# Linear attention with depthwise convolution and a gated feed-forward layer

A Trainium2 kernel in raw Bass, and a series of changes to it. Each change is traced through the code, then its result is given.

The kernel walks over `NB` batches of `CB` = 2 chunks of 512 tokens, and each engine runs its own `step` function, ordered against the others by semaphores. Tokens are normalised, split into float16 high and low parts and transposed; the tensor engine then projects keys, values and queries, and `accumulate` sums key-value products per group of 32 channels in PSUM bank `STATE`. The vector engine masks these sums into `state` and `key_sums`; `denominators` and `numerators` apply them to `q_sb`, and `put_y` adds the convolution held in `local`. The gated feed-forward layer (`gate_up`, `hidden`, `down`) is interleaved with the attention of the previous batch, and `output` joins both branches. The semaphores also pass the eight PSUM banks between the tensor engine, which writes them, and the scalar and vector engines, which read them.

## The inputs

The reference program's inputs, by name, type and shape:

~~~text
L0_attn_x: float32 [8, 1024, 256]
L0_attn_Wq: float32 [256, 256]
L0_attn_Wk: float32 [256, 256]
L0_attn_Wv: float32 [256, 256]
L0_attn_Wp: float32 [256, 256]
L0_attn_bp: float32 [256]
L0_attn_conv_w: float32 [256, 3]
L0_attn_conv_b: float32 [256]
L0_ffn_w_gate: int32 [768, 256]
L0_ffn_w_up: int32 [768, 256]
L0_ffn_w_down: int32 [256, 768]
~~~

## The kernel

This version passes the check below. Parts that the changes do not touch are left out, as marked.

~~~python
from contextlib import ExitStack
import concourse.bass as bass
from concourse import mybir
ALU = mybir.AluOpType
ACT = mybir.ActivationFunctionType
AX = mybir.AxisListType
F32 = mybir.dt.float32
F16 = mybir.dt.float16
I32 = mybir.dt.int32
P = 128
CHUNK = 512
TILES = CHUNK // P
PAIR = 2 * P
BANK = 512
HEADS = 16
EPS = 1e-5
FFN_SCALE = 1.0 / 127.0
EXPONENT = 0x7F800000
EXACT_INT = 2048.0
X_UP = 2.0 ** 10
W_UP = 2.0 ** 14
H_DOWN = 2.0 ** -20
TINY = 2.0 ** -96
WARM_UP = 14
D_BY_ACT = 4
X_SPLIT = 4
FIRST_X_SPLIT = 3
Y_SPLIT = (2, 3)
Y_PROJECT = 4
def build(nc, x, wqT, wkT, wvT, wpT, bp, conv_w, conv_b, wgT, wuT, wdT, out):
    NB, S, D = x.shape
    HID = wgT.shape[1]
    KT = D // P
    J = HID // P
    HPB = HEADS // KT
    HD = D // HEADS
    CB = S // CHUNK
    GROUP = 32
    G = P // GROUP
    DEN_TOKENS = CHUNK // 2
    VW = GROUP + 1
# ... lines 42 to 44 left out
    def at(b, c, per_step, k):
        return b * (CB * per_step) + (c * per_step + k)
    def side_of(b):
        return 1 if isinstance(b, int) and b == NB - 1 else 0
    with ExitStack() as ctx:
        def sb(name, shape, dt=F32):
            return ctx.enter_context(nc.sbuf_tensor(name, shape, dt))
        def sem(name):
            return ctx.enter_context(nc.semaphore(name))
# ... lines 54 to 60 left out
        u_w = [sb(f"u_w{h}", [P, KT, HID], F16) for h in "hl"]
        d_w = [sb(f"d_w{h}", [P, J, D], F16) for h in "hl"]
        cw_raw = sb("cw_raw", [P, KT, 3])
        cb_raw = sb("cb_raw", [P, KT])
        cw = sb("cw", [P, KT, 3])
        cb = sb("cb", [P, KT])
        bp_sb = sb("bp_sb", [P, D])
        ident = sb("ident", [P, P])
        head_mask = sb("head_mask", [P, P])
        group_mask = sb("group_mask", [P, GROUP])
        half = sb("half", [P, TILES])
        GROUPS = [["k", "v", "q"], ["g", "u"], ["d", "cw", "cb", "p"]]
        COL = {n: i for i, n in enumerate(sum(GROUPS, []))}
        maxima = sb("maxima", [P, len(COL)])
        over_all = sb("over_all", [P, len(COL)])
        group_max = sb("group_max", [len(COL), len(GROUPS)])
        spread = sb("spread", [len(COL), len(GROUPS), len(COL)])
        ones = sb("ones", [len(COL), P])
        power = sb("power", [P, len(COL)])
# ... lines 80 to 83 left out
        def col(of, name):
            return of[:, COL[name]:COL[name] + 1]
        def group(of, g):
            return of[:, COL[GROUPS[g][0]]:COL[GROUPS[g][-1]] + 1]
# ... lines 88 to 105 left out
        tap_part = [t[:, :, :, :].rearrange("p a b d -> p a (b d)") for t in (k_exp, k_relu)]
        k_sb = sb("k_sb", [P, TILES, D])
        v_sb = sb("v_sb", [P, TILES, KT * G, VW])
        q_neg = sb("q_neg", [P, KT, CHUNK])
        q_exp = sb("q_exp", [P, KT, CHUNK])
        q_relu = sb("q_relu", [P, KT, CHUNK])
        q_sb = sb("q_sb", [P, CB, KT, CHUNK])
        first_acc = sb("first_acc", [P, KT, VW])
        whole_acc = sb("whole_acc", [P, KT, VW])
        state = sb("state", [P, 2, KT, GROUP])
        key_sums = sb("key_sums", [P, 2, KT, GROUP])
        den = sb("den", [P, DEN_TOKENS])
        rden = sb("rden", [P, CB, DEN_TOKENS])
        over_den = sb("over_den", [P, CB, KT, CHUNK])
        first_q_relu = over_den[:, 1, :, :]
        local = sb("local", [P, KT, S])
        y = sb("y", [P, KT, CHUNK])
        yh = sb("yh", [P, KT, CHUNK], F16)
        yl = sb("yl", [P, KT, CHUNK], F16)
        act_g = sb("act_g", [P, 2, CHUNK])
        hid = sb("hid", [P, 2, CHUNK])
        hh = sb("hh", [P, J, CHUNK], F16)
        hl = sb("hl", [P, J, CHUNK], F16)
        res = sb("res", [P, CB, TILES, D])
        out_sb = sb("out_sb", [P, CB, TILES, D])
        ps = ctx.enter_context(nc.psum_tensor("ps", [P, 8, BANK], F32))
        def gate_bank(j):
            return 2 * ((j + 1) % 2)
        STATE = 6
        DEN = 7
        NUM = [4, 5]
        MAX_BANK = [7, STATE, 7]
        SPREAD_COL = 2 * P
        FIRST_TURNED = [6, 5]
        FIRST_Q = 4
        WP = [4, 5]
        DOWN = [gate_bank(J - 2), 7]
        LAST_DEN = [STATE, 7]
        LAST_NUM = [[6, 7], [2, 3]]
        LAST_WP = [[0, 1], [6, 7]]
        LAST_DOWN = [4, 5]
        def halves(bank):
            return ps[:, bank, :].rearrange("p (k n) -> p k n", k=2)
        w_in = {n: sem(f"w{n}_loaded") for n in ["q", "k", "v", "p", "g", "u", "d"]}
        small_in = sem("small_loaded")
        consts = sem("consts_made")
        ones_made = sem("ones_made")
        maxed = [sem(f"group{g}_maxed") for g in range(len(GROUPS))]
        max_turned = [sem(f"group{g}_max_turned") for g in range(len(GROUPS))]
# ... lines 155 to 172 left out
        rstd_ready, xn_ready = sem("rstd_ready"), sem("xn_ready")
        bias_in, sums_due, norms_due = sem("bias_loaded"), sem("sums_due"), sem("norms_due")
        xb_filled = [sem(f"xb{c}_filled") for c in range(CB)]
        xb_summed = [sem(f"xb{c}_summed") for c in range(CB)]
        xn_h_ready, xn_l_ready = sem("xn_h_ready"), sem("xn_l_ready")
        turns_due = sem("turns_due")
        xh_turned, xl_turned, xT_ready = sem("xh_turned"), sem("xl_turned"), sem("xT_ready")
        kv_done, k_parts, v_ready, k_ready = sem("kv_done"), sem("k_parts"), sem("v_ready"), sem("k_ready")
        acc_done, state_ready = sem("acc_done"), sem("state_ready")
        acc_kept, mask_made = sem("acc_kept"), sem("mask_made")
        q_done, q_parts, q_ready = sem("q_done"), sem("q_parts"), sem("q_ready")
        k_flipped, q_flipped, q_read = sem("k_flipped"), sem("q_flipped"), sem("q_read")
        den_done, den_kept, den_inv = sem("den_done"), sem("den_kept"), sem("den_inv")
        den_spread = [sem(f"den{c}_spread") for c in range(CB)]
        q_divided, num_due, num_done = sem("q_divided"), sem("num_due"), sem("num_done")
        y_ready, yh_ready, yl_ready = sem("y_ready"), sem("yh_ready"), sem("yl_ready")
        wp_done, out_ready = sem("wp_done"), sem("out_ready")
        gu_done, silu_ready, hid_ready = sem("gu_done"), sem("silu_ready"), sem("hid_ready")
        hh_ready, hl_ready, down_done, res_ready = sem("hh_ready"), sem("hl_ready"), sem("down_done"), sem("res_ready")
        tap_scaled = sem("tap_scaled")
        mid_tap, left_tap, conv_done = sem("mid_tap"), sem("left_tap"), sem("conv_done")
        block = ctx.enter_context(nc.Block())
        def run(eng, step):
            step(0, 0, False, True)
# ... lines 197 to 205 left out
        def _(sp):
            def load_weights(n, w, raw):
                sp.dma_start(raw, w.rearrange("(k p) n -> p k n", p=P)).then_inc(w_in[n], 16)
            def ffn_rows(n, w):
                return ffn_raw[n][:, :].rearrange("p (k n) -> p k n", n=w.shape[1])
            def turn(b, c, pairs, slot):
                for tokens, channels, ready, turned in pairs:
                    sp.wait_ge(ready, at(b, c, 2, 0))
                    sp.sem_inc(turns_due, 1)
                    sp.dma_start_transpose(slot(channels).rearrange("p i k t -> p (i k) t"),
                                           tokens[:, :, :].rearrange("p i d -> p (i d)")).then_inc(turned, 16)
            def turn_x(b, c):
                turn(b, c, [(xn_h, xh, xn_h_ready, xh_turned), (xn_l, xl, xn_l_ready, xl_turned)],
                     lambda channels: channels[:, c, :, :, :])
            sp.dma_start(x_in[:, 0, 0:2, :], x_v[0][:, 0:2, :]).then_inc(first_x[0], 16)
            def load_query_weights():
                src = wqT.rearrange("(k p) n -> p k n", p=P)
                for to, start, n in ((0, 0, P), (P, 2 * P - GROUP, GROUP), (P + GROUP, P, P - GROUP)):
                    sp.dma_start(w_raw["q"][:, :, to:to + n], src[:, :, start:start + n]).then_inc(w_in["q"], 16)
            load_query_weights()
            load_weights("g", wgT, ffn_rows("g", wgT))
            load_weights("u", wuT, ffn_rows("u", wuT))
            sp.dma_start(x_in[:, 1, :, :], x_v[1]).then_inc(x_loaded[1], 16)
            load_weights("d", wdT, ffn_rows("d", wdT))
            load_weights("p", wpT, w_raw["p"][:, :, :])
            sp.dma_start(cw_raw[:, :, :], conv_w.rearrange("(k p) t -> p k t", p=P)).then_inc(small_in, 16)
            sp.dma_start(cb_raw[:, :], conv_b.rearrange("(k p) -> p k", p=P),
                         allow_slow_non_contiguous=True).then_inc(small_in, 16)
            sp.dma_start(bp_sb[:, :], bp.rearrange("(o n) -> o n", o=1).broadcast_to([P, D])).then_inc(bias_in, 16)
            def fill_bias(c):
                sp.dma_start(xb[:, c, :, :],
                             bp_sb[:, :].unsqueeze(1).broadcast_to([P, TILES, D])).then_inc(xb_filled[c], 16)
            sp.wait_ge(bias_in, 16)
            for c in range(CB):
                fill_bias(c)
            def spread_den(b, c):
                sp.wait_ge(den_inv, at(b, c, 1, 1))
                for k in range(KT):
                    for h in range(2):
# ... lines 245 to 248 left out
            def store(b, c):
                sp.wait_ge(out_ready, at(b, c, 2, 2))
                sp.dma_start(out_v[b * CB + c], out_sb[:, c, :, :]).then_inc(out_stored[c], 16)
            def store_pair(b, c, p):
                tiles = slice(2 * p, 2 * p + 2)
                sp.wait_ge(out_ready, at(b, c, 2, p + 1))
                sp.dma_start(out_v[b * CB + c][:, tiles, :], out_sb[:, c, tiles, :]).then_inc(out_stored[c], 16)
            def step(b, c, attend, ahead):
                if attend:
                    spread_den(b - 1, c)
                if not ahead:
                    spread_den(b, 0)
                    spread_den(b, 1)
                if not (isinstance(b, int) and b == NB - 1):
                    sp.wait_ge(xn_ready, at(b, c, 2, 2))
                    if isinstance(b, int) and b == 0 and c == 0:
                        sp.wait_ge(first_normed, 1)
                    sp.dma_start(x_in[:, c, :, :], x_v[CB * b + (c + CB)]).then_inc(x_loaded[c], 16)
                if ahead:
                    turn_x(*((b, 1) if c == 0 else (b + 1, 0)))
                if attend:
                    store(b - 1, c)
                if not (isinstance(b, int) and b == NB - 1):
                    sp.wait_ge(res_ready, at(b, c, 2, 2))
                    fill_bias(c)
# ... lines 274 to 282 left out
            def add_x(b, c):
                pool.wait_ge(xb_filled[c], b * 16 + 16)
                pool.sem_inc(sums_due, 1)
                pool.dma_start(xb[:, c, :, :], x_v[CB * b + c], accum_op=ALU.add).then_inc(xb_summed[c], 16)
            def normalise(c, i):
                return nc.gpsimd.tensor_scalar(xn[:, i, :], x_in[:, c, i, :], neg_mean[:, c, i:i + 1],
                                               rstd[:, c, i:i + 1], ALU.add, ALU.mult)
# ... lines 290 to 361 left out
            def first_keys(p):
                pool.wait_ge(k_parts, p + 1)
                nc.gpsimd.tensor_tensor(k_sb[:, 2 * p:2 * p + 2, :], k_exp[:, p, :, :], k_relu[:, p, :, :],
                                        ALU.add).then_inc(k_ready, 1)
# ... lines 366 to 376 left out
            def step(b, c, attend, ahead):
                if ahead:
                    nb, ncx = (b, 1) if c == 0 else (b + 1, 0)
                    layernorm(nb, ncx)
                    if isinstance(b, int) and b == 0 and c == 0:
                        first_keys(1)
                        for p in range(2):
                            if p == 1:
                                pool.wait_ge(max_spread[2], 1)
                                pool.sem_inc(norms_due, 1)
                            pool.wait_ge(xn_h_ready, p + 1)
                            tiles = slice(2 * p, 2 * p + 2)
                            nc.gpsimd.tensor_tensor(xn_l[:, tiles, :], xn[:, tiles, :], xn_h[:, tiles, :],
                                                    ALU.subtract).then_inc(xn_l_ready, 1)
                        pool.wait_ge(scaled[2], 1)
                        pool.sem_inc(norms_due, 1)
                        nc.gpsimd.tensor_scalar(d_w[0][:, D_BY_ACT:J, :],
                                                ffn_raw["d"][:, D_BY_ACT * D:J * D].rearrange("p (k n) -> p k n", n=D),
                                                col(scale_up, "d"), None, ALU.mult).then_inc(d_hi, 1)
                        add_x(0, 0)
                    add_x(nb, ncx)
                    if isinstance(b, int) and b == 0 and c == 0:
                        pool.wait_ge(kv_lo, 2)
                    put_xT(nb, ncx)
                if isinstance(b, int) and b == 0 and c == 0:
                    first_middle_taps()
# ... lines 403 to 415 left out
        def _(act):
            def x_high(b, c, pairs=(0, 1)):
                for p in pairs:
# ... lines 419 to 422 left out
                    nc.scalar.activation(xn_h[:, tiles, :], xn[:, tiles, :], ACT.Copy).then_inc(xn_h_ready, 1)
            act.dma_start(x_in[:, 0, 2:TILES, :], x_v[0][:, 2:TILES, :]).then_inc(first_x[1], 16)
            for n, w in (("k", wkT), ("v", wvT)):
                act.dma_start(w_raw[n][:, :, :], w.rearrange("(k p) n -> p k n", p=P)).then_inc(w_in[n], 16)
            nc.scalar.preload_act_table(ACT.Exp)
            def high(dst, src, name, done):
                g = [name in names for names in GROUPS].index(True)
                act.wait_ge(scaled[g], 1)
                nc.scalar.activation(dst, src, ACT.Copy, scale=col(scale_up, name)).then_inc(done, 1)
            for p in range(2):
                act.wait_ge(first_turned, p + 1)
                nc.scalar.activation(xT[:, 0, :, 1 + p * PAIR:1 + (p + 1) * PAIR], halves(FIRST_TURNED[p]),
                                     ACT.Copy).then_inc(first_xT, 1)
            act.wait_ge(first_xT, 2)
            nc.scalar.activation(xh[:, 0, :, :, :], xT[:, 0, :, 1:1 + CHUNK].rearrange("p k (i t) -> p i k t", i=TILES),
                                 ACT.Copy).then_inc(first_xh, 1)
            def middle_tap(b, c, k):
                if k == 0:
                    if isinstance(b, int) and b == 0:
                        act.wait_ge(taps_made, 2)
                    else:
                        act.wait_ge(y_ready, at(b - 1, c, 2, 2))
                nc.scalar.activation(local[:, k, c * CHUNK:(c + 1) * CHUNK], xT[:, c, k, 1:1 + CHUNK],
                                     ACT.Identity, scale=cw[:, k, 1:2], bias=cb[:, k:k + 1]).then_inc(mid_tap, 1)
            def outer_tap(side, k):
                if side == 0 and k == 0:
                    act.wait_ge(k_ready, NB * CB * 2)
                nc.scalar.activation(tap_part[side][:, k, :], xT[:, 1, k, 2 * side:2 * side + CHUNK], ACT.Copy,
                                     scale=cw[:, k, 2 * side:2 * side + 1]).then_inc(tap_scaled, 1)
            def y_high(b, c, p):
                cols = slice(p * PAIR, (p + 1) * PAIR)
                act.wait_ge(y_ready, at(b, c, 2, p + 1))
                nc.scalar.activation(yh[:, :, cols], y[:, :, cols], ACT.Copy).then_inc(yh_ready, 1)
            def step(b, c, attend, ahead):
                past = not (isinstance(b, int) and b == 0 and c == 0)
                def key_parts(p):
                    bank = 2 * p
                    act.wait_ge(kv_done, at(b, c, 2, p + 1))
                    if past:
                        act.wait_ge(k_ready, at(b, c - 1, 2, p + 1))
                    nc.scalar.activation(k_neg[:, p, :, :], ps[:, bank:bank + 2, 0:D], ACT.Relu,
                                         scale=k_flip if past else -1.0 / X_UP).then_inc(k_flipped, 1)
# ... lines 465 to 468 left out
                    if past:
                        act.wait_ge(acc_done, at(b, c - 1, 2, p + 1))
                    elif p == 0:
                        act.wait_ge(ones_made, 3)
                    for i in range(2):
                        ins = nc.scalar.activation(v_sb[:, 2 * p + i, :, 0:GROUP],
                                                   ps[:, bank + i, D:2 * D].rearrange("p (g n) -> p g n", n=GROUP),
                                                   ACT.Copy, scale=1.0 if past else col(scale_up, "v"))
                    ins.then_inc(v_ready, 1)
                    act.wait_ge(k_flipped, at(b, c, 2, p + 1))
                    nc.scalar.activation(k_exp[:, p, :, :], k_neg[:, p, :, :], ACT.Exp,
                                         scale=-1.0).then_inc(k_parts, 1)
                def query_parts():
                    act.wait_ge(q_done, at(b, c, 1, 1))
                    if past and not (isinstance(b, int) and b == 0):
                        act.wait_ge(q_ready, at(b, c - 1, 1, 1))
# ... lines 485 to 496 left out
                def hidden_high(j):
                    act.wait_ge(hid_ready, at(b, c, J, j + 1))
                    if past and j == 0:
                        act.wait_ge(down_done, at(b, c - 1, 2, 2))
                    nc.scalar.activation(hh[:, j, :], hid[:, j % 2, :], ACT.Copy).then_inc(hh_ready, 1)
# ... lines 502 to 562 left out
        def _(dve):
# ... lines 564 to 602 left out
            def scale_op(ins):
                ops[0] += 1
                ins.then_inc(small_op, 1)
                dve.wait_ge(small_op, ops[0])
            def across(g):
                n = len(GROUPS[g])
                dve.wait_ge(max_turned[g], 1)
                nc.vector.tensor_reduce(group_max[0:n, g:g + 1], ps[0:n, MAX_BANK[g], 0:P], AX.X, ALU.max).then_inc(max_found[g], 1)
                dve.wait_ge(max_found[g], 1)
                nc.vector.tensor_scalar(spread[0:n, g, 0:n], ident[0:n, 0:n], group_max[0:n, g:g + 1], None,
                                        ALU.mult).then_inc(max_spread[g], 1)
            def powers(g):
# ... lines 615 to 618 left out
                scale_op(nc.vector.tensor_scalar(pow_.bitcast(I32), group(over_all, g).bitcast(I32), EXPONENT, None,
                                                 ALU.bitwise_and))
                scale_op(nc.vector.reciprocal(up, pow_))
                scale_op(nc.vector.tensor_scalar(up, up, W_UP, None, ALU.mult))
            def maximum(n, src, dims):
                g = [n in names for names in GROUPS].index(True)
                nc.vector.tensor_reduce(col(maxima, n), src, dims, ALU.max,
                                        apply_absolute_value=True).then_inc(maxed[g], 1)
            def weight_maximum(n):
                dve.wait_ge(w_in[n], 48 if n == "q" else 16)
                if n in w_raw:
                    maximum(n, w_raw[n][:, :, :], AX.XY)
                else:
                    maximum(n, ffn_raw[n][:, :], AX.X)
            def low(dst, src, name, hi, halved, n, done):
                dve.wait_ge(halved, n)
                nc.vector.scalar_tensor_tensor(out=dst, in0=src, scalar=col(scale_up, name), in1=hi, op0=ALU.mult,
                                               op1=ALU.subtract).then_inc(done, 1)
            def ffn_blocks(n, k):
                return ffn_raw[n][:, :].rearrange("p (k n) -> p k n", k=k)
            def gate_up_high(n, w, src):
                nc.vector.tensor_scalar(w, src, col(scale_up, n), None, ALU.mult).then_inc(gate_up_hi, 1)
            def feature_scales(n, flip, down):
                nc.vector.tensor_scalar(flip, col(power, n), -1.0 / (X_UP * W_UP), None, ALU.mult)
                return nc.vector.tensor_scalar(down, col(power, n), 1.0 / (X_UP * W_UP), None, ALU.mult)
# ... lines 644 to 665 left out
            def gate_up_low_halves():
                dve.wait_ge(gate_up_seen, 1)
                with dve.If(dve.value_load(gate_up_wide[0:1, 0:1].bitcast(I32))):
                    for n, w in (("g", g_w), ("u", u_w)):
                        low(w[1][:, :, :], ffn_blocks(n, KT), n, w[0][:, :, :], gate_up_hi, 3, gate_up_lo)
            def late_maxima():
                weight_maximum("p")
                dve.wait_ge(small_in, 32)
                maximum("cw", cw_raw[:, :, :], AX.XY)
                maximum("cb", cb_raw[:, :], AX.X)
# ... lines 676 to 683 left out
            def down_low_half():
                dve.wait_ge(down_seen, 1)
                with dve.If(dve.value_load(wide[0:1, 2:3].bitcast(I32))):
                    low(d_w[1][:, :, :], ffn_blocks("d", J), "d", d_w[0][:, :, :], d_hi, 2, d_lo)
            def projection_scales():
                nc.vector.scalar_tensor_tensor(out=y_down, in0=col(power, "p"), scalar=2 * W_UP ** -2, in1=part_b,
                                               op0=ALU.mult, op1=ALU.mult)
            def attention_scales():
# ... lines 692 to 698 left out
                scale_op(nc.vector.tensor_scalar(y_up, part_c, W_UP / 2, None, ALU.mult))
                nc.vector.tensor_tensor(cb[:, :], cb_raw[:, :], y_up.broadcast_to([P, KT]), ALU.mult).then_inc(taps_made, 1)
                nc.vector.scalar_tensor_tensor(out=cw[:, :, :], in0=cw_raw[:, :, :], scalar=1.0 / X_UP,
                                               in1=y_up.unsqueeze(2).broadcast_to([P, KT, 3]), op0=ALU.mult,
# ... lines 703 to 705 left out
            def divide_one(b, c, bank):
                dve.wait_ge(den_done, at(b, c, 1, 1))
                if not (isinstance(b, int) and b == 0 and c == 0):
                    dve.wait_ge(den_inv, at(b, c, 1, 0))
                nc.vector.tensor_scalar(den[:, :], ps[:, bank, 0:DEN_TOKENS], 1e-6, None, ALU.max).then_inc(den_kept, 1)
                if not (isinstance(b, int) and b == 0):
                    dve.wait_ge(den_spread[c], b * 64)
                dve.wait_ge(den_kept, at(b, c, 1, 1))
                nc.vector.reciprocal(rden[:, c, :], den[:, :]).then_inc(den_inv, 1)
            def divide_q(b, c):
                dve.wait_ge(den_spread[c], b * 64 + 64)
                nc.vector.tensor_tensor(q_sb[:, c, :, :], q_sb[:, c, :, :], over_den[:, c, :, :],
                                        ALU.mult).then_inc(q_divided, 1)
            def put_y(b, c, p, banks):
                cols = slice(p * PAIR, (p + 1) * PAIR)
                dve.wait_ge(num_done, at(b, c, 1, 1))
                if p == 0:
                    dve.wait_ge(conv_done, at(b, c, KT, KT))
                if not (isinstance(b, int) and b == 0 and c == 0):
                    dve.wait_ge(yl_ready, at(b, c, 2, p - 1))
                    dve.wait_ge(wp_done, at(b, c, 2, p - 1))
                both = ps[:, banks[0]:banks[1] + 1, cols]
                nc.vector.scalar_tensor_tensor(out=y[:, :, cols], in0=both, scalar=attn_to_y,
                                               in1=local[:, :, c * CHUNK + p * PAIR:c * CHUNK + (p + 1) * PAIR],
                                               op0=ALU.mult, op1=ALU.add).then_inc(y_ready, 1)
            def y_low(b, c, p):
                cols = slice(p * PAIR, (p + 1) * PAIR)
                dve.wait_ge(yh_ready, at(b, c, 2, p + 1))
                nc.vector.tensor_tensor(yl[:, :, cols], y[:, :, cols], yh[:, :, cols],
                                        ALU.subtract).then_inc(yl_ready, 1)
            def output(b, c, p, banks):
                dve.wait_ge(wp_done, at(b, c, 2, p + 1))
                dve.wait_ge(res_ready, at(b, c, 2, p + 1))
                if not (isinstance(b, int) and b == 0):
                    dve.wait_ge(out_stored[c], b * 16)
                nc.vector.scalar_tensor_tensor(out=out_sb[:, c, 2 * p:2 * p + 2, :], in0=halves(banks[p]),
                                               scalar=y_down, in1=res[:, c, 2 * p:2 * p + 2, :],
                                               op0=ALU.mult, op1=ALU.add).then_inc(out_ready, 1)
            def last_output(banks):
                dve.wait_ge(wp_done, NB * CB * 2)
                dve.wait_ge(res_ready, NB * CB * 2)
                dve.wait_ge(out_stored[1], (NB - 1) * 16)
                for i in range(2):
                    nc.vector.scalar_tensor_tensor(out=out_sb[:, 1, 2 + i, :], in0=ps[:, banks[1], i * D:(i + 1) * D],
                                                   scalar=y_down, in1=res[:, 1, 2 + i, :],
                                                   op0=ALU.mult, op1=ALU.add).then_inc(out_ready, 1)
            def tap(b, c, k, side):
                done, before = (left_tap, mid_tap) if side == 0 else (conv_done, left_tap)
                dve.wait_ge(before, at(b, c, KT, k + 1))
                here = local[:, k, c * CHUNK:(c + 1) * CHUNK]
                nc.vector.scalar_tensor_tensor(out=here, in0=xT[:, c, k, side:side + CHUNK],
                                               scalar=cw[:, k, side:side + 1], in1=here,
                                               op0=ALU.mult, op1=ALU.add).then_inc(done, 1)
            def step(b, c, attend, ahead):
                past = not (isinstance(b, int) and b == 0 and c == 0)
# ... lines 761 to 763 left out
                def put_k(p):
                    dve.wait_ge(k_parts, at(b, c, 2, p + 1))
                    if past:
                        dve.wait_ge(acc_done, at(b, c - 1, 2, p + 1))
                    nc.vector.tensor_tensor(k_sb[:, 2 * p:2 * p + 2, :], k_exp[:, p, :, :], k_relu[:, p, :, :],
                                            ALU.add).then_inc(k_ready, 1)
                def relu_q():
                    dve.wait_ge(q_flipped, at(b, c, 1, 1))
# ... lines 772 to 774 left out
                    nc.vector.tensor_scalar(q_relu[:, :, :], ps[:, bank:bank + 2, :], q_down, 0.0, ALU.mult,
                                            ALU.max).then_inc(q_read, 1)
                def put_first_q():
                    dve.wait_ge(q_parts, 1)
                    dve.wait_ge(q_read, 1)
                    nc.vector.tensor_tensor(q_sb[:, 0, :, :], q_sb[:, 0, :, :], first_q_relu,
                                            ALU.add).then_inc(q_ready, 1)
                def put_q(b, c):
                    dve.wait_ge(q_parts, at(b, c, 1, 1))
                    dve.wait_ge(q_read, at(b, c, 1, 1))
                    nc.vector.tensor_tensor(q_sb[:, c, :, :], q_exp[:, :, :], q_relu[:, :, :],
                                            ALU.add).then_inc(q_ready, 1)
                def put_state():
                    dve.wait_ge(acc_done, at(b, c, 2, 2))
                    acc = ps[:, STATE, 0:KT * VW].rearrange("p (k n) -> p k n", k=KT)
                    if c == 0:
                        nc.vector.tensor_copy(first_acc[:, :, :], acc).then_inc(acc_kept, 1)
                        return
                    if isinstance(b, int) and b == 0:
                        dve.wait_ge(consts, 7)
                        dve.wait_ge(ones_made, 4)
                        nc.vector.tensor_reduce(group_mask[:, :], head_mask[:, :].rearrange("p (g n) -> p n g", n=GROUP),
                                                AX.X, ALU.max).then_inc(mask_made, 1)
                        dve.wait_ge(mask_made, 1)
                    dve.wait_ge(acc_kept, at(b, c, 1, 0))
                    nc.vector.tensor_tensor(whole_acc[:, :, :], first_acc[:, :, :], acc, ALU.add).then_inc(acc_kept, 1)
                    dve.wait_ge(acc_kept, at(b, c, 1, 1))
                    nc.vector.tensor_tensor(state[:, side_of(b), :, :], whole_acc[:, :, 0:GROUP],
                                            group_mask[:, :].unsqueeze(1).broadcast_to([P, KT, GROUP]), ALU.mult)
                    nc.vector.tensor_tensor(key_sums[:, side_of(b), :, 0:HPB],
                                            whole_acc[:, :, GROUP:VW].broadcast_to([P, KT, HPB]),
                                            head_mask[:, 0:P:HD].unsqueeze(1).broadcast_to([P, KT, HPB]),
                                            ALU.mult).then_inc(state_ready, 1)
                def hidden(j):
                    dve.wait_ge(silu_ready, at(b, c, J, j + 1))
                    if past or j >= 2:
                        dve.wait_ge(hl_ready, at(b, c, J, j - 1))
                    nc.vector.scalar_tensor_tensor(out=hid[:, j % 2, :], in0=act_g[:, j % 2, :], scalar=h_mul,
                                                   in1=ps[:, gate_bank(j) + 1, :], op0=ALU.mult,
                                                   op1=ALU.mult).then_inc(hid_ready, 1)
                def hidden_low(j):
                    dve.wait_ge(hh_ready, at(b, c, J, j + 1))
                    nc.vector.tensor_tensor(hl[:, j, :], hid[:, j % 2, :], hh[:, j, :],
                                            ALU.subtract).then_inc(hl_ready, 1)
                def put_res(p, banks):
                    dve.wait_ge(down_done, at(b, c, 2, p + 1))
                    dve.wait_ge(xb_summed[c], b * 16 + 16)
                    if attend:
                        dve.wait_ge(out_ready, at(b - 1, c, 2, p + 1))
                    nc.vector.scalar_tensor_tensor(out=res[:, c, 2 * p:2 * p + 2, :], in0=halves(banks[p]),
                                                   scalar=f_down, in1=xb[:, c, 2 * p:2 * p + 2, :],
                                                   op0=ALU.mult, op1=ALU.add).then_inc(res_ready, 1)
                if not past:
                    gate_up_scales()
# ... lines 829 to 947 left out
        def _(pe):
            def tiles_of(bank):
                return ps[:, bank, :].rearrange("p (i t) -> p i t", i=TILES)
            TERMS = [(0, 0), (1, 0), (0, 1)]
# ... lines 952 to 958 left out
            def warm(n):
                for _ in range(n):
                    nc.tensor.matmul(ps[:, 3, 0:P], ident[:, :], ident[:, :], start=True, stop=True)
# ... lines 962 to 967 left out
            def spread_maxima(g):
                n = len(GROUPS[g])
                pe.wait_ge(max_spread[g], 1)
                nc.tensor.matmul(ps[:, MAX_BANK[g], SPREAD_COL:SPREAD_COL + n], ones[0:n, :], spread[0:n, g, 0:n], start=True,
                                 stop=True).then_inc(reduced[g], 1)
# ... lines 973 to 982 left out
            def project_first(p, i, n):
                pe.wait_ge(first_xT, p + 1)
                pe.wait_ge(w_in[n], 16)
                t, half = 2 * p + i, "kv".index(n)
                for k in range(KT):
# ... lines 988 to 996 left out
                for k in range(KT):
                    for h in range(2):
                        g = (2 * k + h) * GROUP
                        ins = nc.tensor.matmul(ps[g:g + GROUP, bank, 0:DEN_TOKENS], key_sums[:, side_of(b), k, :],
                                               q_sb[:, c, k, h * DEN_TOKENS:(h + 1) * DEN_TOKENS], start=True, stop=True,
                                               tile_position=(0, g))
                ins.then_inc(den_done, 1)
            def numerators(b, c, banks):
                pe.wait_ge(q_divided, at(b, c, 1, 1))
                pe.sem_inc(num_due, 1)
                for k in range(KT):
                    for r in range(G):
                        rows, g = slice(r * GROUP, (r + 1) * GROUP), (r - k) % G * GROUP
                        ins = nc.tensor.matmul(ps[g:g + GROUP, banks[k], :], state[rows, side_of(b), k, :], q_sb[rows, c, k, :],
                                               start=True, stop=True, tile_position=(r * GROUP, g))
                ins.then_inc(num_done, 1)
            def project_y(b, c, p, banks):
                pe.wait_ge(yl_ready, at(b, c, 2, p + 1))
                for i in range(2):
                    t = slice((2 * p + i) * P, (2 * p + i + 1) * P)
                    ins = three(ps[:, banks[p], i * D:(i + 1) * D], lambda s, k: (yh, yl)[s][:, k, t],
                                lambda m, k: p_w[m][:, k, :])
                ins.then_inc(wp_done, 1)
            def step(b, c, attend, ahead):
                zero = isinstance(b, int) and b == 0
# ... lines 1022 to 1042 left out
                    ins.then_inc(kv_done, 1)
                def accumulate(p):
                    pe.wait_ge(k_ready, at(b, c, 2, p + 1))
                    pe.wait_ge(v_ready, at(b, c, 2, p + 1))
                    if p == 0 and past:
                        pe.wait_ge(acc_kept, at(b, c, 1, 0))
                    for i in (2 * p, 2 * p + 1):
                        for k in range(KT):
                            for g in range(G):
                                at_row = (g + k) % G * GROUP
                                rows = slice(at_row, at_row + GROUP)
                                ins = nc.tensor.matmul(ps[rows, STATE, k * VW:(k + 1) * VW],
                                                       k_sb[:, i, k * P + g * GROUP:k * P + (g + 1) * GROUP],
                                                       v_sb[:, i, k * G + g, :], start=(i == 0 and k == 0),
                                                       stop=(i == TILES - 1), skip_group_check=True,
                                                       tile_position=(0, at_row))
                    ins.then_inc(acc_done, 1)
                def project_q():
                    if past:
                        pe.wait_ge(v_ready, at(b, c, 2, 1))
                    else:
                        pe.wait_ge(first_xl, 1)
                        pe.wait_ge(q_hi, 1)
                        pe.wait_ge(q_lo, 1)
                    bank = 0 if past else FIRST_Q
                    for m in range(KT):
                        ins = three(tiles_of(bank + m), lambda s, k: q_w[s][:, k, m * P:(m + 1) * P],
                                    lambda s, k: x2[s][:, c, :, k, :])
                    ins.then_inc(q_done, 1)
                def gate_up(j):
                    if j == 0:
                        pe.wait_ge(v_ready, at(b, c, 2, 2))
                    elif j == 1 and not past:
                        pe.wait_ge(v_ready, 1)
                    elif j == 1:
                        pe.wait_ge(q_read, at(b, c, 1, 1))
                    else:
                        pe.wait_ge(hid_ready, at(b, c, J, j - 1))
                    for n, w in enumerate((g_w, u_w)):
                        dst = tiles_of(gate_bank(j) + n)
                        cols = slice(j * P, (j + 1) * P)
                        for k in range(KT):
                            nc.tensor.matmul(dst, w[0][:, k, cols], xh[:, c, :, k, :], start=(k == 0), stop=False)
                    with pe.If(is_wide["gate_up"]):
                        pe.wait_ge(gate_up_lo, 2)
                        for n, w in enumerate((g_w, u_w)):
                            for k in range(KT):
                                nc.tensor.matmul(tiles_of(gate_bank(j) + n), w[1][:, k, j * P:(j + 1) * P],
                                                 xh[:, c, :, k, :], start=False, stop=False)
                    for n, w in enumerate((g_w, u_w)):
                        for k in range(KT):
                            ins = nc.tensor.matmul(tiles_of(gate_bank(j) + n), w[0][:, k, j * P:(j + 1) * P],
                                                   xl[:, c, :, k, :], start=False, stop=(k == KT - 1))
                    ins.then_inc(gu_done, 1)
                def down(p, banks):
                    def both(h, w, j, start=False, stop=False):
                        for i in range(2):
                            t = slice((2 * p + i) * P, (2 * p + i + 1) * P)
                            ins = nc.tensor.matmul(ps[:, banks[p], i * D:(i + 1) * D], h[:, j, t], w[:, j, :],
                                                   start=start and i == 0, stop=stop, skip_group_check=True)
                        return ins
                    def high_half(j):
                        if p == 0:
                            pe.wait_ge(hh_ready, at(b, c, J, j + 1))
                        both(hh, d_w[0], j, start=(j == 0))
                    def low_half(j):
                        if p == 0:
                            pe.wait_ge(hl_ready, at(b, c, J, j + 1))
                        return both(hl, d_w[0], j, stop=(j == J - 1))
                    for j in range(J - 1):
                        high_half(j)
                    for j in range(J - 2):
                        low_half(j)
                    high_half(J - 1)
                    with pe.If(is_wide["down"]):
                        pe.wait_ge(d_lo, 1)
                        for j in range(J):
                            both(hh, d_w[1], j)
                    for j in range(J - 2, J):
                        ins = low_half(j)
                    ins.then_inc(down_done, 1)
# ... lines 1124 to 1185 left out
                else:
                    gate_up(2)
                    denominators(b, 0, LAST_DEN[0])
                    gate_up(3)
                    denominators(b, 1, LAST_DEN[1])
                    gate_up(4)
                    project_y(b - 1, c, 0, WP)
                    gate_up(5)
                    project_y(b - 1, c, 1, WP)
                    numerators(b, 0, LAST_NUM[0])
                    pe.wait_ge(hid_ready, at(b, c, J, J))
                    pe.wait_ge(out_ready, at(b - 1, c, 2, 1))
                    down(0, LAST_DOWN)
                    numerators(b, 1, LAST_NUM[1])
                    project_y(b, 0, 0, LAST_WP[0])
                    project_y(b, 0, 1, LAST_WP[0])
                    pe.wait_ge(out_ready, at(b - 1, c, 2, 2))
                    down(1, LAST_DOWN)
                    project_y(b, 1, 0, LAST_WP[1])
                    project_y(b, 1, 1, LAST_WP[1])
            is_wide = {}
            run(pe, step)
_T = ["L0_attn_Wq", "L0_attn_Wk", "L0_attn_Wv", "L0_attn_Wp", "L0_ffn_w_gate", "L0_ffn_w_up", "L0_ffn_w_down"]
_INS = ["L0_attn_x", "L0_attn_Wq", "L0_attn_Wk", "L0_attn_Wv", "L0_attn_Wp", "L0_attn_bp", "L0_attn_conv_w",
        "L0_attn_conv_b", "L0_ffn_w_gate", "L0_ffn_w_up", "L0_ffn_w_down"]
def kernel(**inputs):
# ... lines 1212 to 1217 left out
    for name in _INS:
# ... lines 1219 to 1221 left out
        args.append(nc.dram_tensor(f"in_{name}_dram", a.shape, _mybir.dt.from_np(a.dtype), kind="ExternalInput").ap())
    x = arrays["in_L0_attn_x_dram"]
    out = nc.dram_tensor("out_0_dram", x.shape, _mybir.dt.from_np(x.dtype), kind="ExternalOutput").ap()
# ... lines 1225 to 1228 left out
~~~

## The check

Each version is built for the chip and then run in the instruction-level simulator with its race detector on. The run must end, and the outputs must be finite and agree with the reference within bounds. A version can fail by a data race (a PSUM bank conflict among them), a semaphore race, a deadlock, NaN or inf, wrong values, a read of memory that it has not written, or a refusal by the build. The simulator fills memory that was never written with NaN and refuses most reads of bytes that still belong to an earlier tile.

## Change 1, to the kernel above

~~~diff
--- before.py
+++ after.py
@@ -67,7 +67,6 @@
         bp_sb = sb("bp_sb", [P, D])
         ident = sb("ident", [P, P])
         head_mask = sb("head_mask", [P, P])
-        group_mask = sb("group_mask", [P, GROUP])
         half = sb("half", [P, TILES])
         GROUPS = [["k", "v", "q"], ["g", "u"], ["d", "cw", "cb", "p"]]
         COL = {n: i for i, n in enumerate(sum(GROUPS, []))}
@@ -112,7 +111,7 @@
         q_sb = sb("q_sb", [P, CB, KT, CHUNK])
         first_acc = sb("first_acc", [P, KT, VW])
         whole_acc = sb("whole_acc", [P, KT, VW])
-        state = sb("state", [P, 2, KT, GROUP])
+        state = sb("state", [P, 2, KT, P])
         key_sums = sb("key_sums", [P, 2, KT, GROUP])
         den = sb("den", [P, DEN_TOKENS])
         rden = sb("rden", [P, CB, DEN_TOKENS])
@@ -179,7 +178,7 @@
         xh_turned, xl_turned, xT_ready = sem("xh_turned"), sem("xl_turned"), sem("xT_ready")
         kv_done, k_parts, v_ready, k_ready = sem("kv_done"), sem("k_parts"), sem("v_ready"), sem("k_ready")
         acc_done, state_ready = sem("acc_done"), sem("state_ready")
-        acc_kept, mask_made = sem("acc_kept"), sem("mask_made")
+        acc_kept = sem("acc_kept")
         q_done, q_parts, q_ready = sem("q_done"), sem("q_parts"), sem("q_ready")
         k_flipped, q_flipped, q_read = sem("k_flipped"), sem("q_flipped"), sem("q_read")
         den_done, den_kept, den_inv = sem("den_done"), sem("den_kept"), sem("den_inv")
@@ -218,11 +217,7 @@
                 turn(b, c, [(xn_h, xh, xn_h_ready, xh_turned), (xn_l, xl, xn_l_ready, xl_turned)],
                      lambda channels: channels[:, c, :, :, :])
             sp.dma_start(x_in[:, 0, 0:2, :], x_v[0][:, 0:2, :]).then_inc(first_x[0], 16)
-            def load_query_weights():
-                src = wqT.rearrange("(k p) n -> p k n", p=P)
-                for to, start, n in ((0, 0, P), (P, 2 * P - GROUP, GROUP), (P + GROUP, P, P - GROUP)):
-                    sp.dma_start(w_raw["q"][:, :, to:to + n], src[:, :, start:start + n]).then_inc(w_in["q"], 16)
-            load_query_weights()
+            load_weights("q", wqT, w_raw["q"][:, :, :])
             load_weights("g", wgT, ffn_rows("g", wgT))
             load_weights("u", wuT, ffn_rows("u", wuT))
             sp.dma_start(x_in[:, 1, :, :], x_v[1]).then_inc(x_loaded[1], 16)
@@ -625,7 +620,7 @@
                 nc.vector.tensor_reduce(col(maxima, n), src, dims, ALU.max,
                                         apply_absolute_value=True).then_inc(maxed[g], 1)
             def weight_maximum(n):
-                dve.wait_ge(w_in[n], 48 if n == "q" else 16)
+                dve.wait_ge(w_in[n], 16)
                 if n in w_raw:
                     maximum(n, w_raw[n][:, :, :], AX.XY)
                 else:
@@ -793,14 +788,14 @@
                     if isinstance(b, int) and b == 0:
                         dve.wait_ge(consts, 7)
                         dve.wait_ge(ones_made, 4)
-                        nc.vector.tensor_reduce(group_mask[:, :], head_mask[:, :].rearrange("p (g n) -> p n g", n=GROUP),
-                                                AX.X, ALU.max).then_inc(mask_made, 1)
-                        dve.wait_ge(mask_made, 1)
                     dve.wait_ge(acc_kept, at(b, c, 1, 0))
                     nc.vector.tensor_tensor(whole_acc[:, :, :], first_acc[:, :, :], acc, ALU.add).then_inc(acc_kept, 1)
                     dve.wait_ge(acc_kept, at(b, c, 1, 1))
-                    nc.vector.tensor_tensor(state[:, side_of(b), :, :], whole_acc[:, :, 0:GROUP],
-                                            group_mask[:, :].unsqueeze(1).broadcast_to([P, KT, GROUP]), ALU.mult)
+                    nc.vector.tensor_tensor(
+                        state[:, side_of(b), :, :].rearrange("p k (g n) -> p k g n", n=GROUP),
+                        whole_acc[:, :, 0:GROUP].unsqueeze(2).broadcast_to([P, KT, G, GROUP]),
+                        head_mask[:, :].rearrange("p (g n) -> p g n", n=GROUP).unsqueeze(1)
+                        .broadcast_to([P, KT, G, GROUP]), ALU.mult)
                     nc.vector.tensor_tensor(key_sums[:, side_of(b), :, 0:HPB],
                                             whole_acc[:, :, GROUP:VW].broadcast_to([P, KT, HPB]),
                                             head_mask[:, 0:P:HD].unsqueeze(1).broadcast_to([P, KT, HPB]),
@@ -1003,12 +998,8 @@
                 ins.then_inc(den_done, 1)
             def numerators(b, c, banks):
                 pe.wait_ge(q_divided, at(b, c, 1, 1))
-                pe.sem_inc(num_due, 1)
                 for k in range(KT):
-                    for r in range(G):
-                        rows, g = slice(r * GROUP, (r + 1) * GROUP), (r - k) % G * GROUP
-                        ins = nc.tensor.matmul(ps[g:g + GROUP, banks[k], :], state[rows, side_of(b), k, :], q_sb[rows, c, k, :],
-                                               start=True, stop=True, tile_position=(r * GROUP, g))
+                    ins = nc.tensor.matmul(ps[:, banks[k], :], state[:, side_of(b), k, :], q_sb[:, c, k, :], start=True, stop=True)
                 ins.then_inc(num_done, 1)
             def project_y(b, c, p, banks):
                 pe.wait_ge(yl_ready, at(b, c, 2, p + 1))
@@ -1049,13 +1040,12 @@
                     for i in (2 * p, 2 * p + 1):
                         for k in range(KT):
                             for g in range(G):
-                                at_row = (g + k) % G * GROUP
-                                rows = slice(at_row, at_row + GROUP)
+                                rows = slice(g * GROUP, (g + 1) * GROUP)
                                 ins = nc.tensor.matmul(ps[rows, STATE, k * VW:(k + 1) * VW],
                                                        k_sb[:, i, k * P + g * GROUP:k * P + (g + 1) * GROUP],
                                                        v_sb[:, i, k * G + g, :], start=(i == 0 and k == 0),
                                                        stop=(i == TILES - 1), skip_group_check=True,
-                                                       tile_position=(0, at_row))
+                                                       tile_position=(0, g * GROUP))
                     ins.then_inc(acc_done, 1)
                 def project_q():
                     if past:
~~~

The change makes `state` a full masked [P, P] block per channel half, loads `wqT` in its own order with one DMA, drops the row rotation in `accumulate`, and lets `numerators` issue one matmul per half. Two things are to be checked: whether `q_sb`, `whole_acc` and `head_mask` agree on the channel of every row, and whether every remaining wait on `w_in["q"]` and `num_due` can be met.

After the diff, `load_weights("q", wqT, w_raw["q"][:, :, :])` copies the columns in source order, so row p of half k of `q_sb` is channel 128k + p. `accumulate` takes key channels from `k * P + g * GROUP` and writes them at partitions 32g, so row p of `whole_acc` is also channel 128k + p, and its first 32 columns are the values of group p // 32. `state` repeats these columns in four blocks. `head_mask`, with 16 channels to a head, keeps in row p only the columns of its own head, which lie in block p // 32. The full matmul therefore puts channel j on partition j, the order in which `put_y` adds `local`.

`w_in["q"]` now receives 16 from one DMA, and `weight_maximum`, its one printed waiter, asks for 16. `num_due` loses `pe.sem_inc(num_due, 1)`, and no printed line waits on it. `mask_made` loses creation, increment and wait together, while `head_mask` stays behind `consts` 7 and `ones_made` 4. Every printed wait is met.

Verdict: it passes the check.

Result: the version passed the check.

## Change 2, to the kernel above

~~~diff
--- before.py
+++ after.py
@@ -133,7 +133,8 @@
             return 2 * ((j + 1) % 2)
         STATE = 6
         DEN = 7
-        NUM = [4, 5]
+        NUM = [4, 5, 6, 7]
+        NUM_COL = 2 * P
         MAX_BANK = [7, STATE, 7]
         SPREAD_COL = 2 * P
         FIRST_TURNED = [6, 5]
@@ -141,8 +142,8 @@
         WP = [4, 5]
         DOWN = [gate_bank(J - 2), 7]
         LAST_DEN = [STATE, 7]
-        LAST_NUM = [[6, 7], [2, 3]]
-        LAST_WP = [[0, 1], [6, 7]]
+        LAST_NUM = [[6, 7, 2, 3], [0, 1, 6, 7]]
+        LAST_WP = [[2, 3], [0, 6]]
         LAST_DOWN = [4, 5]
         def halves(bank):
             return ps[:, bank, :].rearrange("p (k n) -> p k n", k=2)
@@ -451,7 +452,7 @@
                                      scale=cw[:, k, 2 * side:2 * side + 1]).then_inc(tap_scaled, 1)
             def y_high(b, c, p):
                 cols = slice(p * PAIR, (p + 1) * PAIR)
-                act.wait_ge(y_ready, at(b, c, 2, p + 1))
+                act.wait_ge(y_ready, at(b, c, 2, 2))
                 nc.scalar.activation(yh[:, :, cols], y[:, :, cols], ACT.Copy).then_inc(yh_ready, 1)
             def step(b, c, attend, ahead):
                 past = not (isinstance(b, int) and b == 0 and c == 0)
@@ -716,18 +717,23 @@
                 dve.wait_ge(den_spread[c], b * 64 + 64)
                 nc.vector.tensor_tensor(q_sb[:, c, :, :], q_sb[:, c, :, :], over_den[:, c, :, :],
                                         ALU.mult).then_inc(q_divided, 1)
-            def put_y(b, c, p, banks):
-                cols = slice(p * PAIR, (p + 1) * PAIR)
+            def put_y(b, c, k, banks):
                 dve.wait_ge(num_done, at(b, c, 1, 1))
-                if p == 0:
-                    dve.wait_ge(conv_done, at(b, c, KT, KT))
-                if not (isinstance(b, int) and b == 0 and c == 0):
-                    dve.wait_ge(yl_ready, at(b, c, 2, p - 1))
-                    dve.wait_ge(wp_done, at(b, c, 2, p - 1))
-                both = ps[:, banks[0]:banks[1] + 1, cols]
-                nc.vector.scalar_tensor_tensor(out=y[:, :, cols], in0=both, scalar=attn_to_y,
-                                               in1=local[:, :, c * CHUNK + p * PAIR:c * CHUNK + (p + 1) * PAIR],
-                                               op0=ALU.mult, op1=ALU.add).then_inc(y_ready, 1)
+                dve.wait_ge(conv_done, at(b, c, KT, k + 1))
+                if k == 0 and not (isinstance(b, int) and b == 0 and c == 0):
+                    dve.wait_ge(yl_ready, at(b, c, 2, 0))
+                    dve.wait_ge(wp_done, at(b, c, 2, 0))
+                cols = slice(NUM_COL + k * P, NUM_COL + (k + 1) * P)
+                if banks[2] == banks[0] + 2:
+                    parts = [(ps[:, banks[0]:banks[0] + TILES, cols], slice(0, CHUNK))]
+                else:
+                    parts = [(ps[:, banks[2 * p]:banks[2 * p] + 2, cols], slice(p * PAIR, (p + 1) * PAIR)) for p in range(2)]
+                for part, to in parts:
+                    near = local[:, k, c * CHUNK + to.start:c * CHUNK + to.stop]
+                    ins = nc.vector.scalar_tensor_tensor(out=y[:, k, to].rearrange("p (i t) -> p i t", t=P), in0=part,
+                                                         scalar=attn_to_y, in1=near.rearrange("p (i t) -> p i t", t=P),
+                                                         op0=ALU.mult, op1=ALU.add)
+                ins.then_inc(y_ready, 1)
             def y_low(b, c, p):
                 cols = slice(p * PAIR, (p + 1) * PAIR)
                 dve.wait_ge(yh_ready, at(b, c, 2, p + 1))
@@ -1004,11 +1010,15 @@
             def numerators(b, c, banks):
                 pe.wait_ge(q_divided, at(b, c, 1, 1))
                 pe.sem_inc(num_due, 1)
-                for k in range(KT):
+                for turn in range(G):
                     for r in range(G):
-                        rows, g = slice(r * GROUP, (r + 1) * GROUP), (r - k) % G * GROUP
-                        ins = nc.tensor.matmul(ps[g:g + GROUP, banks[k], :], state[rows, side_of(b), k, :], q_sb[rows, c, k, :],
-                                               start=True, stop=True, tile_position=(r * GROUP, g))
+                        t = (r + turn) % G
+                        for k in range(KT):
+                            rows, g = slice(r * GROUP, (r + 1) * GROUP), (r - k) % G * GROUP
+                            ins = nc.tensor.matmul(ps[g:g + GROUP, banks[t], NUM_COL + k * P:NUM_COL + (k + 1) * P],
+                                                   state[rows, side_of(b), k, :], q_sb[rows, c, k, t * P:(t + 1) * P],
+                                                   start=True, stop=True, skip_group_check=True,
+                                                   tile_position=(r * GROUP, g))
                 ins.then_inc(num_done, 1)
             def project_y(b, c, p, banks):
                 pe.wait_ge(yl_ready, at(b, c, 2, p + 1))
@@ -1192,10 +1202,11 @@
                     project_y(b - 1, c, 0, WP)
                     gate_up(5)
                     project_y(b - 1, c, 1, WP)
-                    numerators(b, 0, LAST_NUM[0])
                     pe.wait_ge(hid_ready, at(b, c, J, J))
                     pe.wait_ge(out_ready, at(b - 1, c, 2, 1))
+                    numerators(b, 0, LAST_NUM[0])
                     down(0, LAST_DOWN)
+                    pe.wait_ge(y_ready, at(b, 0, 2, 2))
                     numerators(b, 1, LAST_NUM[1])
                     project_y(b, 0, 0, LAST_WP[0])
                     project_y(b, 0, 1, LAST_WP[0])
~~~

The change writes `numerators` by token tile into the upper columns of four banks, makes `put_y` work per channel half, and moves waits in the last step. Two things are to be checked: whether matmuls with `start=True` in banks 6 and 7 leave open `accumulate` sums and unread data intact, and whether `hid_ready`, `out_ready` and `y_ready` can reach the awaited counts before the numerators behind them run.

The new matmuls write columns from `NUM_COL` = 256 up; `accumulate` uses columns 0 to 65 of bank 6, `denominators` columns 0 to 255. A start clears written-bits, not data. `hid_ready` comes from `hidden`, `out_ready` follows `project_y(b - 1, c, 0, WP)` above it, and `y_ready` follows the `num_done` of `numerators(b, 0, LAST_NUM[0])`, issued before that wait. No printed line makes any of them need the numerators behind it.

The loop itself decides. At `turn` 0, r = 1 gives t = 1, and k = 1 gives g = 0: the row tile at 32 writes partitions 0-31 of `banks[1]`, which is bank 5 in `NUM`. At `turn` 1, r = 0 gives t = 1, and k = 0 gives g = 0: the row tile at 0 writes the same quadrant of bank 5. Four matmuls stand between them, and no wait.

The Trainium skill's "PSUM — Partial Sum Buffer" says that different row tiles of one tiling mode writing one bank and quadrant at the same time collide. Each matmul here has 128 columns, so on the chip the collision raises error 1004.

Verdict: it fails with a data race.

Result: the version failed with a data race.

~~~text
PsumBankConflict: PSUM bank conflict (core 0): PE WRITE(ps) and the earlier PE WRITE(ps) both use PSUM bank 5, partitions 0-31, and nothing orders them: the earlier instruction is PE instruction #440 and engine PE is only synchronized with PE instructions through #388. PSUM collision: two Tensor Engine matmuls from different row tiles (stationary operands at SBUF partitions 32 and 0, tiling mode 32x32) write the same PSUM bank quadrant (partitions 0-31 and 0-31) without ordering. The PE array runs different row tiles of one tiling mode concurrently; on trn2 this is NRT error 1004 (PSUM_COLLISION) at 4 or more fp32 columns per matmul and silently wrong sums at 1-2 columns. Order the two with a semaphore wait, or put them on different banks. (neuron-cc's scheduler fences such pairs, in a pass concourse does not run; Tile serializes the accesses to each PSUM bank.)
[cut]
~~~

## Change 3, to the kernel above

~~~diff
--- before.py
+++ after.py
@@ -1049,13 +1049,12 @@
                     for i in (2 * p, 2 * p + 1):
                         for k in range(KT):
                             for g in range(G):
-                                at_row = (g + k) % G * GROUP
-                                rows = slice(at_row, at_row + GROUP)
+                                rows = slice(g * GROUP, (g + 1) * GROUP)
                                 ins = nc.tensor.matmul(ps[rows, STATE, k * VW:(k + 1) * VW],
                                                        k_sb[:, i, k * P + g * GROUP:k * P + (g + 1) * GROUP],
                                                        v_sb[:, i, k * G + g, :], start=(i == 0 and k == 0),
                                                        stop=(i == TILES - 1), skip_group_check=True,
-                                                       tile_position=(0, at_row))
+                                                       tile_position=(0, g * GROUP))
                     ins.then_inc(acc_done, 1)
                 def project_q():
                     if past:
~~~

The change makes `accumulate` write each channel group's sums at partitions `g * GROUP` in both channel halves, without the rotation by `k`. Two things are to be checked: whether row group `r` of `state` and `key_sums` holds the same channels as row group `r` of `q_sb` for every `k`, and whether each `start=True` matmul clears its quadrant of bank `STATE` before the `k = 1` columns are written.

`load_query_weights` fills columns 128-159 of `w_raw["q"]` from source column 224, and columns 160-255 from source column 128. Half 1 of `q_sb` therefore holds group 3 in rows 0-31 and groups 0, 1 and 2 below it. `accumulate` now puts group g at row group g for both k. For k = 0 the rows agree. For k = 1, rows 0-31 of `state` and `key_sums` hold channels 128-159, while the same rows of `q_sb` hold channels 224-255.

With r = 0 and k = 1, `numerators` multiplies these rows and writes at `(r - k) % G * GROUP` = 96. Group 0's sums, weighted by group 3's queries, land on group 3's channels. All four row groups of half 1 are off by one, and `denominators` contracts the same mismatched rows.

At i = 0 and k = 0 the four values of g start all four quadrants of bank 6. By the Trainium skill's "PSUM — Partial Sum Buffer" each start clears the written-bits of the whole bank there, ahead of the writes to columns 33-65. The sums are intact; 128 of 256 attention channels are wrong.

Verdict: it gives wrong values.

Result: the version gave wrong values.

~~~text
output 0 (8, 1024, 256): relative error 2.772e-02 (under 2e-2 is asked for); farthest at (6, 342, 109): 1461.7540283203125 for 1331.09814453125
~~~
